# Banded token transformer, causal layer and expert-choice mixture of experts

A Trainium2 kernel in raw Bass, and a series of changes to it. Each change is traced through the code, then its result is given.

The kernel embeds the tokens, runs `L` layers of banded attention with a feed-forward part, runs one causal layer with a gate, and then lets each of `E` experts choose `CAP` tokens. In the tower, each half pairs the front part of one turn (projection, stacking, row maxima) with the back part of another, over two streams that each own four PSUM banks. Each head's scores are computed twice: the first pass finds the row maxima, which enter the rows of `qT` from `DC` up as two BF16 parts, and the second pass gives transposed scores that the Scalar engine exponentiates into the slots of `pT`. Semaphores per stage and stream order the engines, and `Phase` turns a turn's index into the count to wait for.

## The inputs

The reference program's inputs, by name, type and shape:

~~~text
x: int32 [32, 256]
mask_BS_i1_0: int32 [32, 256]
L0_tok_emb_word: float32 [8000, 192]
L0_tok_emb_pos: float32 [1024, 192]
L0_tok_emb_ln_s: float32 [192]
L0_tok_emb_ln_b: float32 [192]
L0_tok_Wq: float32 [4, 192, 192]
L0_tok_bq: float32 [4, 192]
L0_tok_Wk: float32 [4, 192, 192]
L0_tok_bk: float32 [4, 192]
L0_tok_Wv: float32 [4, 192, 192]
L0_tok_bv: float32 [4, 192]
L0_tok_Wo: float32 [4, 192, 192]
L0_tok_bo: float32 [4, 192]
L0_tok_ln1_s: float32 [4, 192]
L0_tok_ln1_b: float32 [4, 192]
L0_tok_W1: float32 [4, 192, 768]
L0_tok_b1: float32 [4, 768]
L0_tok_W2: float32 [4, 768, 192]
L0_tok_b2: float32 [4, 192]
L0_tok_ln2_s: float32 [4, 192]
L0_tok_ln2_b: float32 [4, 192]
L0_attn_W_attn: float32 [192, 576]
L0_attn_b_attn: float32 [576]
L0_attn_W_proj: float32 [192, 192]
L0_attn_b_proj: float32 [192]
L0_ffn_gate_weight: float32 [16, 192]
L0_ffn_Wg: float32 [16, 768, 192]
L0_ffn_Wu: float32 [16, 768, 192]
L0_ffn_Wd: float32 [16, 192, 768]
L0_ffn_Ws_g: float32 [384, 192]
L0_ffn_Ws_u: float32 [384, 192]
L0_ffn_Ws_d: float32 [192, 384]
~~~

## The kernel

This version passes the check below. Parts that the changes do not touch are left out, as marked.

~~~python
import numpy as np
import concourse.bass as bass
from concourse import mybir
from collections import namedtuple
from contextlib import ExitStack
F32 = mybir.dt.float32
BF16 = mybir.dt.bfloat16
I32 = mybir.dt.int32
ALU = mybir.AluOpType
ACT = mybir.ActivationFunctionType
AX = mybir.AxisListType.X
P = 128
D = 192
DC = 96
NH = 12
DH = 16
S = 256
W = 64
T = S // P
FF = 768
FC = FF // P
FS = 384
FSC = FS // P
E = 16
NST = 2
SLOTS = 6
STK = P
XROW = D + E
NEG_BAND = -1.0e30
NEG_KEY = -1.0e30
M_FLOOR = -4.0e9
SCALE = 0.25
ST = (0, 1)
BAND_COLS = [(0, 0, 192), (192, 64, 192)]
CAUSAL_Q = [(0, 0, 128), (128, 0, 256)]
CAUSAL_K = [(0, 0, 256), (256, 128, 128)]
SCOLS = 384
TOK_FRONT_LINKS = 5
TOK_BACK_LINKS = 10
CAUSAL_FRONT_LINKS = 9
CAUSAL_BACK_LINKS = 6
Turn = namedtuple("Turn", "s it pair wf wb")
Plan = namedtuple("Plan", "input qk proj v h1 up res stats mean center norm")
TOK_PLAN = Plan(input=1, qk=3, proj=2, v=6, h1=8, up=9, res=1, stats=2, mean=2, center=3, norm=4)
CAUSAL_PLAN = Plan(input=0, qk=1, proj=2, v=12, h1=10, up=12, res=2, stats=3, mean=4, center=5, norm=6)
LAG = 2
def constants():
    def cols(ranges, fn):
        m = np.zeros((P, SCOLS), np.float32)
        for t, (c, f0, w) in enumerate(ranges):
            part = (t * P + np.arange(P))[:, None]
            free = (f0 + np.arange(w))[None, :]
            m[:, c:c + w] = fn(part, free)
        return m
    band = lambda a, b: np.where(np.abs(a - b) <= W, 0.0, NEG_BAND)
    masks = np.stack([
        cols(BAND_COLS, band),
        cols(BAND_COLS, band),
        cols(CAUSAL_Q, lambda q, k: np.where(k <= q, 0.0, NEG_BAND)),
# ... lines 60 to 87 left out
def wait_apart(eng, sem, value, held, held_value):
    eng.lower_val(value)
    eng.wait_ge(held, held_value)
    eng.wait_ge(sem, value)
class Semaphores:
    def __init__(self, nc):
        self.nc, self.all = nc, []
    def __call__(self, name):
        self.all.append(self.nc.alloc_semaphore(name))
        return self.all[-1]
    def lift(self, sems):
        for s in sems:
            self.nc.sync.sem_inc(s, 1)
        self.nc.all_engine_barrier()
    def close(self):
        self.nc.clear_and_free_semaphores(self.all)
        self.nc.all_engine_barrier()
        self.all = []
class Phase:
    def __init__(self, sems, counts, tag, lifted):
        self.n, self.lifted = counts, lifted
        self.sem = {k: [sems(f"{tag}_{k}{s}") for s in ST] for k in counts}
        sems.lift([x for k in lifted for x in self.sem[k]])
    def value(self, key, it, k=None):
        n = self.n[key]
        return it * n + ((n if k is None else k) + (key in self.lifted))
    def wait(self, eng, key, s, it, k=None):
        assert k != 0 or key in self.lifted, key
        eng.wait_ge(self.sem[key][s], self.value(key, it, k))
    def wait_apart(self, eng, key, s, it, k, held, held_value):
        wait_apart(eng, self.sem[key][s], self.value(key, it, k), held, held_value)
    def inc(self, ins, key, s):
        ins.then_inc(self.sem[key][s], 16 if key in ("h_in", "am_in", "h_st", "x_st", "y_st", "s_st") else 1)
def build(nc, a, out, B, L, V):
    ctx = ExitStack()
    with ctx:
        N = B * S
        NT = N // P
        PAIRS = B // NST
        NIT = L * PAIRS
        CAP = N // E * 2
        hbuf = nc.dram_tensor("hbuf", [(L + 1) * N + NST * S, D], F32, kind="Internal").ap()
        xs = nc.dram_tensor("xs", [N, XROW], F32, kind="Internal").ap()
        sd = nc.dram_tensor("sd", [E, N], F32, kind="Internal").ap()
        am_d = nc.dram_tensor("am_d", [B + NST, S], F32, kind="Internal").ap()
        ids_d = nc.dram_tensor("ids_d", [E, CAP], I32, kind="Internal").ap()
# ... lines 134 to 137 left out
def embed(nc, a, hbuf, am_d, B, V, HROWS):
    N = B * S
    NT = N // P
    G = 4
    STEPS = NT // G
    PAST = 2
    MASK_LINKS = 15
    with ExitStack() as ctx:
        sb = lambda name, shape, dt: ctx.enter_context(nc.sbuf_tensor("emb_" + name, shape, dt))
# ... lines 147 to 161 left out
        PADW = S + 2 * W
# ... lines 163 to 170 left out
        def _(sp):
            sp.dma_start(ids_raw[:], a["x"].rearrange("b (t p) -> p (b t)", p=P), allow_slow_non_contiguous=True).then_inc(in_sem, 16)
            sp.dma_start(pos[:], a["emb_pos"].rearrange("(t p) d -> p t d", p=P)).then_inc(row_sem, 16)
            sp.dma_start(lnw[:], a["emb_ln"].to_broadcast([P, 2 * D])).then_inc(row_sem, 16)
# ... lines 175 to 207 left out
            def link(ins):
                n[0] += 1
                ins.then_inc(chain, 1)
                dve.wait_ge(chain, n[0])
# ... lines 212 to 261 left out
def tower(nc, a, hbuf, am_d, xs, sd, out, B, L):
    N = B * S
    NT = N // P
    PAIRS = B // NST
    NIT = L * PAIRS
    with ExitStack() as ctx:
        sb = lambda name, shape, dt: ctx.enter_context(nc.sbuf_tensor(name, shape, dt))
        sbs = lambda name, shape, dt: [sb(f"{name}{s}", shape, dt) for s in ST]
        sem = Semaphores(nc)
        bank = [[ctx.enter_context(nc.psum_tensor(f"bank{s}{i}", [P, 512], F32)) for i in range(4)] for s in ST]
        wqkv = sb("wqkv", [DC, 2, 3 * D], F32)
        wo = sb("wo", [DC, 2, D], F32)
        w1 = sb("w1", [DC, 2, FF], F32)
        w2 = sb("w2", [P, FC, D], F32)
        vecf = sb("vecf", [P, 4 * D], F32)
        vec = sb("vec", [P, 5 * D], F32)
        b1 = sb("b1", [P, FC], F32)
        BO = 3 * D
        L1S, L1B, B2, L2S, L2B = (i * D for i in range(5))
        wide = lambda at: vec[:, at:at + D].unsqueeze(1).to_broadcast([P, T, D])
        eye = sb("eye", [P, P], F32)
        eyeb = sb("eyeb", [P, P], BF16)
        maskf = sb("maskf", [P, 4, SCOLS], F32)
        maskb = sb("maskb", [P, 4, SCOLS], BF16)
        window = sb("window", [P, T, S], F32)
        rope = sb("rope", [P, T, 3, DH], F32)
        kb_i = sb("kb_i", [P, NT], I32)
        kb = sb("kb", [P, NT + 2 * NST * T], F32)
        amc = sb("amc", [P, NT], F32)
        half = sb("half", [P, T], F32)
        hcur = sbs("hcur", [P, T, D], F32)
        hT = sbs("hT", [DC, 2, S], F32)
        qk = sbs("qk", [P, T, 2, NH, DH], F32)
        rem = sbs("rem", [P, T, 2, NH, DH], F32)
        vaug = sbs("vaug", [P, T, NH, 32], F32)
        stack = sbs("stack", [P, T, 2, NH, STK], BF16)
        qT = sbs("qT", [P, NH, S], BF16)
        kT = sbs("kT", [P, NH, S], BF16)
        mx = sbs("mx", [P, T, NH], F32)
        mrow = sbs("mrow", [P, T, NH, 32], BF16)
        NPT = 8
        pT = sbs("pT", [P, NPT, SCOLS], F32)
        amb = sbs("amb", [P, S], F32)
        wam = sbs("wam", [P, T, S], F32)
        den = sbs("den", [P, T, NH], F32)
        att = sbs("att", [P, T, D], F32)
        resid = sbs("resid", [P, T, D], F32)
        h1 = sbs("h1", [P, T, D], F32)
        hout = sbs("hout", [P, T, D], F32)
        stt = sbs("stt", [P, T, 6], F32)
        mv = sbs("mv", [P, T, 2], F32)
        ve = sbs("ve", [P, T], F32)
        rstd = sbs("rstd", [P, T], F32)
        gw = sb("gw", [DC, 2, E], F32)
        xr = sbs("xr", [P, T, XROW], F32)
        sig = sbs("sig", [P, T, E], F32)
        sT = sbs("sT", [E, S], F32)
        w_front, w_back = sem("w_front"), sem("w_back")
        c_in, c_ok, kb_ok, half_ok = sem("c_in"), sem("c_ok"), sem("kb_ok"), sem("half_ok")
        common = dict(
            h_in=16, hT_ps=1, hT=1, qk_ps=2, v_ps=1, qk=2, v=1, stk=1, fill=6, ev_v=3, ev_s=3,
            sc1=NH, mx=NH, m=1, mT_ps=3, mT=3, sc2=NH, p=NH, pv=NH, ot=1, otT_ps=2, att=1,
            aT_ps=1, aT=1, wo_ps=1, var1=1, rstd1=1, h1=1, h1T_ps=1, h1T=1)
        ctx.callback(sem.close)
# ... lines 326 to 330 left out
        flat_pT = lambda s: pT[s][:].rearrange("p a b -> p (a b)")
        def pe_transposes(src, dst):
            for c in range(2):
                for t in range(T):
                    last = nc.tensor.transpose(dst[0:DC, c * S + t * P:c * S + (t + 1) * P],
                                               src[:, t, c * DC:(c + 1) * DC], eye[:])
            return last
        def pe_qk(ph, pe, F, t):
            s = F.s
            if t == 0:
                ph.wait(pe, "hT", s, F.it)
                if F.wf is not None:
                    pe.wait_ge(w_front, F.wf)
            for c in range(2):
                last = nc.tensor.matmul(bank[s][1 + t][:, 0:2 * D], hT[s][:, c, t * P:(t + 1) * P],
                                        wqkv[:, c, 0:2 * D], start=(c == 0), stop=(c == 1))
            ph.inc(last, "qk_ps", s)
        def pe_v(ph, pe, F):
            s = F.s
            for t in range(T):
                for c in range(2):
                    last = nc.tensor.matmul(bank[s][3][:, t * D:(t + 1) * D], hT[s][:, c, t * P:(t + 1) * P],
                                            wqkv[:, c, 2 * D:3 * D], start=(c == 0), stop=(c == 1))
            ph.inc(last, "v_ps", s)
        def pe_fill(ph, pe, F, f, bank3_key):
# ... lines 356 to 359 left out
                ph.wait(pe, bank3_key, s, F.it, 0)
            if f == 4:
                ph.wait(pe, "ev_v", s, F.it, 1)
            if f == 5:
                ph.wait(pe, "ev_s", s, F.it, 1)
            dst = bank[s][f % 4][:].bitcast(BF16)
            side, h0 = f // 3, (f % 3) * 4
            for j in range(4):
                for t in range(T):
                    last = nc.tensor.transpose(dst[:, j * S + t * P:j * S + (t + 1) * P],
                                               stack[s][:, t, side, h0 + j, :], eyeb[:])
            ph.inc(last, "fill", s)
        def pe_scores1(ph, pe, F, h, masks, qcols):
            s = F.s
            if h == 0:
                ph.wait(pe, "ev_v", s, F.it)
                ph.wait(pe, "ev_s", s, F.it)
            if h >= 3:
                ph.wait(pe, "mx", s, F.it, h - 2)
            dst = bank[s][h % 3]
            nc.tensor.matmul(dst[:, 0:SCOLS], eyeb[:], maskb[:, masks, :], start=True, stop=False)
            for t, (c0, f0, w) in enumerate(qcols):
                last = nc.tensor.matmul(dst[:, c0:c0 + w], qT[s][:, h, t * P:(t + 1) * P],
                                        kT[s][:, h, f0:f0 + w], start=False, stop=(t == T - 1))
            ph.inc(last, "sc1", s)
        def pe_maxima(ph, pe, F):
            s = F.s
            ph.wait(pe, "m", s, F.it)
            for f in range(3):
                dst = bank[s][f][:].bitcast(BF16)
                for j in range(4):
                    for t in range(T):
                        last = nc.tensor.transpose(dst[DC:P, j * S + t * P:j * S + (t + 1) * P],
                                                   mrow[s][:, t, f * 4 + j, :], eyeb[:], tile_position=(0, DC))
                ph.inc(last, "mT_ps", s)
        def pe_scores2(ph, pe, K, h, masks, kcols):
            s = K.s
            if h == 0:
                ph.wait(pe, "mT", s, K.it)
            if h >= 2:
                ph.wait(pe, "p", s, K.it, h - 1)
            dst = bank[s][h % 2]
            nc.tensor.matmul(dst[:, 0:SCOLS], eyeb[:], maskb[:, masks + 1, :], start=True, stop=False)
            for t, (c0, f0, w) in enumerate(kcols):
                last = nc.tensor.matmul(dst[:, c0:c0 + w], kT[s][:, h, t * P:(t + 1) * P],
                                        qT[s][:, h, f0:f0 + w], start=False, stop=(t == T - 1))
            ph.inc(last, "sc2", s)
        def pe_products(ph, pe, K, g, kcols):
            s = K.s
            if g == 0:
                ph.wait(pe, "v", s, K.it)
            ph.wait(pe, "p", s, K.it, 4 * g + 4)
            dst = bank[s][2 + g // 2]
            at = (g % 2) * S
            (_, _, w0), (c1, f1, w1_) = kcols
            parts = [(0, 0, 0, w0), (1, c1, f1, w0 - f1), (1, c1 + w0 - f1, w0, f1 + w1_ - w0)]
            parts = [part for part in parts if part[3]]
            for n, (t, c0, f0, w) in enumerate(parts):
                for j in range(4):
                    last = nc.tensor.matmul(dst[32 * j:32 * j + 32, at + f0:at + f0 + w],
                                            vaug[s][:, t, 4 * g + j, :], pT[s][:, (4 * g + j) % NPT, c0:c0 + w],
                                            start=(n == 0), stop=(n == len(parts) - 1), tile_position=(0, 32 * j))
                    if n == len(parts) - 1:
                        ph.inc(last, "pv", s)
        def pe_unkept(ph, pe, K):
            s = K.s
            ph.wait(pe, "wam", s, K.it)
            for t in range(T):
                for k in range(T):
                    last = nc.tensor.matmul(
                        bank[s][0][:, t * D:(t + 1) * D], wam[s][:, k, t * P:(t + 1) * P],
                        vaug[s][:, k, :, 0:DH], start=(k == 0), stop=(k == T - 1))
            ph.inc(last, "u_ps", s)
        def pe_output(ph, pe, K):
            s = K.s
            oT = qk[s][:].rearrange("p t s h d -> p (t s h d)")
            ph.wait(pe, "ot", s, K.it)
            for t in range(T):
                for g in range(3):
                    last = nc.tensor.transpose(bank[s][1 + t][:, g * P:(g + 1) * P],
                                               oT[:, g * S + t * P:g * S + (t + 1) * P], eye[:])
                ph.inc(last, "otT_ps", s)
        def pe_att_T(ph, pe, K):
            ph.wait(pe, "att", K.s, K.it)
            ph.inc(pe_transposes(att[K.s], bank[K.s][3]), "aT_ps", K.s)
        def pe_project(ph, pe, K):
            s = K.s
            ph.wait(pe, "aT", s, K.it)
            if K.wb is not None:
                pe.wait_ge(w_back, K.wb)
            for t in range(T):
# ... lines 451 to 453 left out
            ph.inc(last, "wo_ps", s)
        def pe_h1_T(ph, pe, K, src):
            ph.wait(pe, "h1", K.s, K.it)
            ph.inc(pe_transposes(src[K.s], bank[K.s][3]), "h1T_ps", K.s)
# ... lines 458 to 467 left out
        def pe_down(ph, pe, K):
            s = K.s
            for t in range(T):
                for f in range(FC):
                    if t == 0 and f in (0, FC - 2, FC - 1):
                        ph.wait(pe, "g", s, K.it, max(FC - 2, f + 1))
                    last = nc.tensor.matmul(bank[s][3][:, t * D:(t + 1) * D],
                                            flat_pT(s)[:, f * S + t * P:f * S + (t + 1) * P], w2[:, f, :],
                                            start=(f == 0), stop=(f == FC - 1))
            ph.inc(last, "w2_ps", s)
# ... lines 478 to 507 left out
        def tensor_half(ph, pe, F, K):
            causal = ph is not tok
            qcols, kcols, masks = (CAUSAL_Q, CAUSAL_K, 2) if causal else (BAND_COLS, BAND_COLS, 0)
            plan, up = (CAUSAL_PLAN, pe_shared_up) if causal else (TOK_PLAN, pe_up)
            for h in range(NH + LAG):
                if K and h < NH:
                    pe_scores2(ph, pe, K, h, masks, kcols)
                if F and h == plan.input:
                    if causal:
                        ph.wait(pe, "sT", F.s, F.it, 0)
                    ph.wait(pe, "x0" if causal else "h_in", F.s, F.it)
                    ph.inc(pe_transposes((h1 if causal else hcur)[F.s], bank[F.s][0]), "hT_ps", F.s)
                if F and h in (plan.qk, plan.qk + 1):
                    pe_qk(ph, pe, F, h - plan.qk)
                if K and h >= 3 + LAG and (h - 3 - LAG) % 4 == 0:
                    pe_products(ph, pe, K, (h - 3 - LAG) // 4, kcols)
            for f in range(6):
                if K and f == 2:
                    pe_output(ph, pe, K)
                if K and not causal and f == 5:
                    pe_unkept(ph, pe, K)
                if F:
                    pe_fill(ph, pe, F, f, "y" if causal else "r2")
            for h in range(NH):
                if K and h == 0:
                    pe_att_T(ph, pe, K)
                if K and h == plan.proj:
                    pe_project(ph, pe, K)
                if F and h == plan.v:
                    pe_v(ph, pe, F)
                if K and h == plan.h1:
                    pe_h1_T(ph, pe, K, xr if causal else h1)
                if K and h >= plan.up:
                    up(ph, pe, K, h - plan.up)
                if F:
                    pe_scores1(ph, pe, F, h, masks, qcols)
            if F and plan.v == NH:
                pe_v(ph, pe, F)
            if K:
                for f in range(NH - plan.up, FSC if causal else FC):
                    up(ph, pe, K, f)
            if F:
                pe_maxima(ph, pe, F)
            if K:
                (pe_shared_down if causal else pe_down)(ph, pe, K)
        def scalar_half(ph, act, F, K):
            causal = ph is not tok
            plan = CAUSAL_PLAN if causal else TOK_PLAN
            for h in range(NH):
                if K:
                    s = K.s
                    ph.wait(act, "sc2", s, K.it, h + 1)
                    if h >= NPT:
                        ph.wait(act, "pv", s, K.it, h - NPT + 1)
                    ph.inc(nc.scalar.activation(pT[s][:, h % NPT, :], bank[s][h % 2][:, 0:SCOLS], ACT.Exp,
                                                scale=SCALE), "p", s)
                if F and h == plan.input:
                    ph.wait(act, "hT_ps", F.s, F.it)
                    ph.inc(nc.scalar.copy(hT[F.s][:], bank[F.s][0][0:DC, :]), "hT", F.s)
            if K:
                oT = qk[K.s][:].rearrange("p t s h d -> p (t s h d)")
                ph.wait(act, "pv", K.s, K.it)
                nc.scalar.copy(oT[:, 0:2 * S], bank[K.s][2][:])
                ph.inc(nc.scalar.copy(oT[:, 2 * S:3 * S], bank[K.s][3][:, 0:S]), "ot", K.s)
# ... lines 572 to 602 left out
            def __init__(self, ph, dve, turn, key):
                self.ph, self.dve, self.key, self.s, self.k = ph, dve, key, turn.s, 0
                self.base = turn.it * ph.n[key]
            def link(self, fn):
                if self.k:
                    self.wait()
                self.inc(fn())
            def inc(self, ins):
                self.k += 1
                ins.then_inc(self.ph.sem[self.key][self.s], 1)
            def wait(self):
                self.dve.wait_ge(self.ph.sem[self.key][self.s], self.base + self.k)
            def wait_apart(self, held, held_value):
                wait_apart(self.dve, self.ph.sem[self.key][self.s], self.base + self.k, held, held_value)
            def end(self):
                assert self.k == self.ph.n[self.key], (self.key, self.k)
        def norm_stats(ch, x):
            nc.vector.bn_stats(stt[ch.s][:, 0, :], x[:, 0, :])
            ch.inc(nc.vector.bn_stats(stt[ch.s][:, 1, :], x[:, 1, :]))
        def norm_mean(ch):
            s = ch.s
            ch.wait_apart(c_ok, 9)
            nc.vector.bn_aggr(mv[s][:, 0, :], stt[s][:, 0, :])
            ch.inc(nc.vector.bn_aggr(mv[s][:, 1, :], stt[s][:, 1, :]))
        def norm_var(ch, key, eps):
            s = ch.s
            ch.wait()
            ch.ph.inc(nc.vector.tensor_scalar(ve[s][:], mv[s][:, :, 1], eps, None, ALU.add), key, s)
        def norm_scale(ch, it, x, dst, key, done=None):
            s = ch.s
            ch.ph.wait(ch.dve, key, s, it)
            for t in range(T):
                last = nc.vector.tensor_scalar(dst[:, t, :], x[:, t, :], mv[s][:, t, 0:1],
                                               rstd[s][:, t:t + 1], ALU.subtract, ALU.mult)
            ch.inc(last) if done is None else ch.ph.inc(last, done, s)
        def norm_center(ch, x, scale):
            s = ch.s
            for t in range(T):
                last = nc.vector.scalar_tensor_tensor(x[:, t, :], x[:, t, :], mv[s][:, t, 0:1], vec[:, scale:scale + D],
                                                      ALU.subtract, ALU.mult)
            ch.inc(last)
        def norm_finish(ch, it, x, key, shift, done):
            s = ch.s
            ch.ph.wait(ch.dve, key, s, it)
            ch.wait()
            for t in range(T):
                last = nc.vector.scalar_tensor_tensor(x[:, t, :], x[:, t, :], rstd[s][:, t:t + 1], vec[:, shift:shift + D],
                                                      ALU.mult, ALU.add)
            ch.ph.inc(last, done, s)
# ... lines 652 to 667 left out
        def rotary(eng, step, s, t):
# ... lines 669 to 676 left out
            step(lambda: eng.tensor_tensor(
                heads(qk), heads(qk), rope[:, t, 0, :].unsqueeze(1).to_broadcast([P, 2 * NH, DH]), ALU.mult))
            step(lambda: eng.tensor_tensor(heads(qk), heads(qk), heads(rem), ALU.add))
        def dve_stack(ph, dve, ch, F, kbcol):
            s = F.s
            flat = lambda x: x[:].rearrange("p t s h d -> p (t s h) d")
            sl = lambda i: stack[s][:].rearrange("p t s h (m d) -> p (t s h) m d", d=DH)[:, :, i, :]
            side = lambda w: stack[s][:, :, w].rearrange("p t h (m d) -> p t h m d", d=DH)
            ph.wait(dve, "qk", s, F.it)
            ch.link(lambda: nc.vector.tensor_copy(sl(0), flat(qk[s])))
# ... lines 687 to 690 left out
            nc.vector.tensor_tensor(side(1)[:, :, :, 4], rem[s][:, :, 1], side(1)[:, :, :, 1], ALU.subtract)
            for w, dst, src in ((0, 2, 0), (0, 4, 0), (0, 3, 1), (1, 3, 0), (1, 5, 0), (1, 2, 1)):
                nc.vector.tensor_copy(side(w)[:, :, :, dst], side(w)[:, :, :, src])
            ph.inc(nc.vector.tensor_copy(stack[s][:, :, 1, :, DC], kbcol.unsqueeze(2).to_broadcast([P, T, NH])),
                   "stk", s)
        def dve_fill(ph, dve, F, f):
            s = F.s
            dst = (qT if f < 3 else kT)[s][:, (f % 3) * 4:(f % 3) * 4 + 4, :]
            ph.wait(dve, "fill", s, F.it, f + 1)
            ph.inc(nc.vector.tensor_copy(dst, bank[s][f % 4][:].bitcast(BF16)), "ev_v", s)
        def dve_row_max(ph, dve, F, h, qcols):
            s = F.s
            ph.wait(dve, "sc1", s, F.it, h + 1)
            src = bank[s][h % 3]
            if qcols is BAND_COLS:
                last = nc.vector.tensor_reduce(mx[s][:, :, h], src[:, 0:SCOLS].rearrange("p (t k) -> p t k", t=T),
                                               AX, ALU.max)
            else:
                for t, (c0, _, w) in enumerate(qcols):
                    last = nc.vector.tensor_reduce(mx[s][:, t, h:h + 1], src[:, c0:c0 + w], AX, ALU.max)
            ph.inc(last, "mx", s)
        def dve_maxima(ph, dve, ch, F):
            s = F.s
            ph.wait(dve, "mx", s, F.it)
            ch.inc(nc.vector.tensor_scalar(mx[s][:], mx[s][:], M_FLOOR, None, ALU.max))
            ch.link(lambda: nc.vector.tensor_copy(mrow[s][:, :, :, 1], mx[s][:]))
            ch.wait()
            ph.inc(nc.vector.tensor_tensor(mrow[s][:, :, :, 2], mx[s][:], mrow[s][:, :, :, 1], ALU.subtract), "m", s)
            ch.end()
        def dve_maxima_rows(ph, dve, F):
            for f in range(3):
                ph.wait(dve, "mT_ps", F.s, F.it, f + 1)
                ph.inc(nc.vector.tensor_copy(qT[F.s][DC:P, f * 4:f * 4 + 4, :], bank[F.s][f][DC:P, :].bitcast(BF16)),
                       "mT", F.s)
        def o_tokens(s, t):
            return bank[s][1 + t][:, 0:SCOLS].rearrange("p (h d) -> p h d", d=32)
        def dve_sums(ph, dve, ch, K, am):
            s = K.s
            ph.wait(dve, "otT_ps", s, K.it)
            for t in range(T):
                if am is not None:
                    last = nc.vector.tensor_scalar(den[s][:, t], o_tokens(s, t)[:, :, DH], am[:, t:t + 1], None, ALU.add)
                else:
# ... lines 734 to 748 left out
        def dve_add_unkept(ph, dve, ch, K):
            s = K.s
            ch.wait()
            ph.wait(dve, "u_ps", s, K.it)
            ph.inc(nc.vector.tensor_tensor(flat_tok(att[s]), flat_tok(att[s]), bank[s][0][:, 0:2 * D], ALU.add), "att", s)
        def input_norm_begin(ph, dve, turn):
            ch = Chain(ph, dve, turn, "nl")
            ph.wait(dve, "h_in", turn.s, turn.it)
            norm_stats(ch, hcur[turn.s])
            norm_mean(ch)
            norm_var(ch, "var0", 1e-5)
            ch.end()
        def input_norm_end(ph, dve, turn):
            norm_scale(Chain(ph, dve, turn, "nl"), turn.it, hcur[turn.s], h1[turn.s], "rstd0", "x0")
# ... lines 763 to 858 left out
        def input_rstd(ph, pool, s, it):
            ph.wait(pool, "var0", s, it)
            ph.inc(nc.gpsimd.tensor_tensor(rstd[s][:], ve[s][:], half[:], ALU.pow), "rstd0", s)
# ... lines 862 to 906 left out
            half_of(ph, eng, None, Turn(1, last, last, None, None))
        def setup_dve(dve):
            dve.wait_ge(c_in, 16 * 6)
            nc.vector.tensor_copy(eyeb[:], eye[:]).then_inc(c_ok, 1)
            nc.vector.tensor_copy(maskb[:], maskf[:]).then_inc(c_ok, 1)
            nc.vector.memset(kb[:, NT:], 0.0).then_inc(c_ok, 1)
            nc.vector.tensor_scalar(kb[:, 0:NT], kb_i[:], 0, -NEG_KEY, ALU.is_gt, ALU.mult).then_inc(kb_ok, 1)
            dve.wait_ge(kb_ok, 1)
            nc.vector.tensor_scalar(kb[:, 0:NT], kb[:, 0:NT], NEG_KEY, None, ALU.add).then_inc(c_ok, 1)
            for s in ST:
                nc.vector.memset(vaug[s][:], 0.0)
                nc.vector.memset(mrow[s][:], 0.0)
                nc.vector.memset(stack[s][:, :, :, :, DC:], 0.0).then_inc(kb_ok, 1)
            dve.wait_ge(kb_ok, 3)
            for s in ST:
                nc.vector.memset(vaug[s][:, :, :, DH:DH + 1], 1.0)
                nc.vector.memset(mrow[s][:, :, :, 0:1], 1.0)
                nc.vector.memset(stack[s][:, :, 0, :, DC:DC + 1], 1.0)
                nc.vector.memset(stack[s][:, :, 1, :, DC + 1:DC + 3], -1.0).then_inc(c_ok, 1)
            nc.vector.memset(ve[0][:], 1.0).then_inc(c_ok, 1)
            nc.vector.memset(ve[1][:], 1.0).then_inc(c_ok, 1)
            nc.vector.memset(rstd[0][:], 1.0).then_inc(c_ok, 1)
            dve.wait_ge(c_ok, 9)
        with nc.Block() as block:
            @block.sync
            def _(sp):
                sp.dma_start(eye[:], a["c_eye"]).then_inc(c_in, 16)
                sp.dma_start(maskf[:], a["c_masks"].rearrange("m p c -> p m c")).then_inc(c_in, 16)
                sp.dma_start(window[:], a["c_window"]).then_inc(c_in, 16)
                sp.dma_start(rope[:], a["c_rope"]).then_inc(c_in, 16)
                sp.dma_start(kb_i[:], a["mask"].rearrange("b (t p) -> p (b t)", p=P), allow_slow_non_contiguous=True).then_inc(c_in, 16)
                sp.dma_start(amc[:], am_d[0:B, :].rearrange("b (t p) -> p (b t)", p=P), allow_slow_non_contiguous=True).then_inc(c_in, 16)
                def load_h(it_in, s):
                    rows = hbuf[bass.ds(it_in * (NST * S) + s * S, S), :]
                    tok.inc(sp.dma_start(hcur[s][:], rows.rearrange("(t p) d -> p t d", p=P)), "h_in", s)
                def load_am(pair, s):
                    tok.inc(sp.dma_start(amb[s][:], am_d[bass.ds(pair * NST + s, 1), :].to_broadcast([P, S])), "am_in", s)
                def loads(F):
                    s = F.s
                    tok.wait_apart(sp, "hb", s, F.it, 1, c_in, 96)
                    tok.wait(sp, "hT_ps", s, F.it)
                    tok.wait_apart(sp, "h_st", s, F.it, 0, c_in, 96)
                    load_h(F.it + 1, s)
                    tok.wait_apart(sp, "wam", s, F.it, None, c_in, 96)
                    load_am(F.pair + 1, s)
                def store(K):
                    s = K.s
                    tok.wait_apart(sp, "h2", s, K.it, None, c_in, 96)
                    rows = hbuf[bass.ds((K.it + PAIRS) * (NST * S) + s * S, S), :]
                    tok.inc(sp.dma_start(rows.rearrange("(t p) d -> p t d", p=P), hout[s][:]), "h_st", s)
                def load_front(l):
                    sp.dma_start(wqkv[:], a["wqkv"][bass.ds(l, 1)].rearrange("o p c n -> (o p) c n")).then_inc(w_front, 16)
                    sp.dma_start(vecf[:], a["vec"][bass.ds(l, 1), 0:4 * D].to_broadcast([P, 4 * D])).then_inc(w_front, 16)
                def load_back(l):
                    for dst, key in ((wo, "wo"), (w1, "w1"), (w2, "w2")):
                        sp.dma_start(dst[:], a[key][bass.ds(l, 1)].rearrange("o p c n -> (o p) c n")).then_inc(w_back, 16)
                    sp.dma_start(vec[:], a["vec"][bass.ds(l, 1), 4 * D:9 * D].to_broadcast([P, 5 * D])).then_inc(w_back, 16)
                    sp.dma_start(b1[:], a["b1"][bass.ds(l, 1)].rearrange("o p n -> (o p) n")).then_inc(w_back, 16)
                load_front(0)
                for s in ST:
                    load_h(0, s)
                    load_am(0, s)
                load_back(0)
                loads(Turn(0, 0, 0, None, None))
                with sp.Fori(0, L) as l:
                    with sp.Fori(0, PAIRS - 1) as i:
                        it = l * PAIRS + i
                        loads(Turn(1, it, i, None, None))
                        store(Turn(0, it, i, None, None))
                        loads(Turn(0, it + 1, i + 1, None, None))
                        store(Turn(1, it, i, None, None))
# ... lines 978 to 993 left out
            def _(pool):
                nc.gpsimd.memset(half[:], -0.5).then_inc(half_ok, 1)
                pool.wait_ge(half_ok, 1)
                pool.wait_ge(c_ok, 9)
                token_layers(pool, pool_half)
            @block.scalar
            def _(act):
                token_layers(act, scalar_half)
            @block.vector
            def _(dve):
                setup_dve(dve)
                token_layers(dve, vector_half)
            @block.tensor
            def _(pe):
                pe.wait_ge(c_ok, 9)
                token_layers(pe, tensor_half)
        layer_sems.close()
# ... lines 1011 to 1015 left out
        with nc.Block() as block:
            @block.sync
            def _(sp):
                sp.dma_start(gw[:], a["gw"]).then_inc(c_in, 16)
                def load_h(i, s):
                    rows = hbuf[bass.ds(i * (NST * S) + (L * N + s * S), S), :]
                    car.inc(sp.dma_start(hcur[s][:], rows.rearrange("(t p) d -> p t d", p=P)), "h_in", s)
                def sync_half(ph, sp, F, K):
# ... lines 1024 to 1028 left out
                    if K:
# ... lines 1030 to 1032 left out
                        ph.inc(sp.dma_start(xs[rows, :].rearrange("(t p) d -> p t d", p=P), xr[s][:]), "x_st", s)
                        ph.wait_apart(sp, "sT", s, K.it, None, c_in, 16 * 7)
                        ph.inc(sp.dma_start(sd[:, rows], sT[s][:]), "s_st", s)
                        ph.wait(sp, "y", s, K.it)
# ... lines 1037 to 1044 left out
            def _(pool):
                for s in ST:
                    input_rstd(car, pool, s, 0)
                causal_layer(pool, pool_half, car)
            @block.scalar
            def _(act):
                act.wait_ge(c_in, 16 * 7)
                causal_layer(act, scalar_half, car)
            @block.vector
            def _(dve):
                dve.wait_ge(c_in, 16 * 7)
                for s in ST:
                    input_norm_begin(car, dve, Turn(s, 0, 0, None, None))
                    input_norm_end(car, dve, Turn(s, 0, 0, None, None))
                causal_layer(dve, vector_half, car)
            @block.tensor
            def _(pe):
                pe.wait_ge(c_in, 16 * 7)
                causal_layer(pe, tensor_half, car)
def choose(nc, a, sd, ids_d, N, CAP):
    SEG = P // E
    LEN = N // SEG
    NBLK = LEN // P
    NTILE = SEG * NBLK
    HI = CAP // 32
    with ExitStack() as ctx:
        sb = lambda name, shape, dt: ctx.enter_context(nc.sbuf_tensor("sel_" + name, shape, dt))
# ... lines 1072 to 1100 left out
        ps_cnt = ctx.enter_context(nc.psum_tensor("ps_cnt", [P, 512], F32))
        ps_tr = [ctx.enter_context(nc.psum_tensor(f"ps_tr{u}", [P, 512], F32)) for u in range(2)]
        ps_id = [ctx.enter_context(nc.psum_tensor(f"ps_id{u}", [P, 512], F32)) for u in range(2)]
# ... lines 1104 to 1128 left out
        def _(dve):
# ... lines 1130 to 1135 left out
            with dve.Fori(0, 30) as k:
# ... lines 1137 to 1145 left out
                nc.vector.scalar_tensor_tensor(out=thr[:], in0=cand[:], scalar=flag[:], in1=thr[:],
                                               op0=ALU.mult, op1=ALU.max).then_inc(thr_ok, 1)
            dve.wait_ge(thr_ok, 31)
            n = [0]
            def link(ins):
                n[0] += 1
                ins.then_inc(chain, 1)
                dve.wait_ge(chain, n[0])
# ... lines 1154 to 1174 left out
            for w in range(2):
                for c in range(NBLK // 4 if NBLK >= 4 else 1):
# ... lines 1177 to 1179 left out
                    nc.vector.tensor_copy(hlT[:, w, c * 4:c * 4 + nb, :].rearrange("p c r -> p (c r)"),
                                          ps_tr[k % 2][:, 0:nb * P]).then_inc(hlT_ok, 1)
            dve.wait_ge(hlT_ok, 2 * max(NBLK // 4, 1))
            def tables(i):
                for u in range(2):
# ... lines 1185 to 1219 left out
        def _(pool):
            with pool.Fori(0, E // 2) as i:
                pool.wait_ge(oc[0], i + 1)
                nc.gpsimd.tensor_tensor(oh_lo[0][:, :, 1, :], oh_lo[0][:, :, 0, :],
                                        tileb[:].unsqueeze(2).to_broadcast([P, NTILE, 32]), ALU.mult).then_inc(by_tile, 1)
        @block.tensor
        def _(pe):
            pe.wait_ge(tab_in, 16 * 8)
            with pe.Fori(0, 30) as k:
                pe.wait_ge(cnt_ok, k + 1)
                nc.tensor.matmul(ps_cnt[:, 0:1], same[:], cnt[:], start=True, stop=True).then_inc(tot_ok, 1)
            pe.wait_ge(blk_in, 1)
            pe.wait_ge(chain, 2)
            pe.wait_ge(thr_ok, 31)
            nc.tensor.matmul(ps_cnt[:, 0:1], same[:], cnts[:, 0:1], start=True, stop=True)
            nc.tensor.matmul(ps_cnt[:, 1:2], before[:], cnts[:, 1:2], start=True, stop=True).then_inc(blk_out, 1)
            pe.wait_ge(blk_in, 2)
            nc.tensor.matmul(ps_cnt[:, 2:3], before[:], cnts[:, 3:4], start=True, stop=True).then_inc(blk_out, 1)
            pe.wait_ge(hl_ok, 1)
            nf = max(NBLK // 4, 1)
# ... lines 1240 to 1259 left out
def experts(nc, a, xs, ids_d, out, N, CAP):
    G = CAP // P
    HALF = 512
    NHALF = CAP // HALF
    y_out = out.rearrange("b s d -> (b s) d")
    U = (0, 1)
    with ExitStack() as ctx:
        sb = lambda name, shape, dt: ctx.enter_context(nc.sbuf_tensor("exp_" + name, shape, dt))
# ... lines 1268 to 1278 left out
        ps_x = [ctx.enter_context(nc.psum_tensor(f"ps_x{i}", [P, 512], F32)) for i in range(2)]
        ps_g = [ctx.enter_context(nc.psum_tensor(f"ps_g{i}", [P, 512], F32)) for i in range(2)]
        ps_u = [ctx.enter_context(nc.psum_tensor(f"ps_u{i}", [P, 512], F32)) for i in range(2)]
        ps_y = [ctx.enter_context(nc.psum_tensor(f"ps_y{i}", [P, 512], F32)) for i in range(2)]
# ... lines 1283 to 1289 left out
        NX = G // 2
        NF = NHALF * FC
# ... lines 1292 to 1297 left out
            def load(e, u):
                one = bass.ds(e, 1)
                sp.dma_start(idx[u][:], ids_d[one, :].rearrange("o (p g) -> (o p) g", g=G)).then_inc(i_in[u], 16)
                for dst, key in ((wg, "ewg"), (wu, "ewu"), (wd, "ewd")):
                    sp.dma_start(dst[u][:], a[key][one].rearrange("o p c n -> (o p) c n")).then_inc(w_in[u], 16)
# ... lines 1303 to 1311 left out
            def gather(i, u):
                wait_apart(pool, i_in[u], i * 16 + 16, eye_in, 16)
                for g in range(G):
                    pool.indirect_dma_start(xg[u][:, g, :], None, xs,
                                            bass.IndirectOffsetOnAxis(ap=idx[u][:, g:g + 1], axis=0)
                                            ).then_inc(g_in[u], 16)
# ... lines 1318 to 1338 left out
        def _(act):
            def read_xT(e):
                for k in range(1, NX, 2):
                    act.wait_ge(xT_ps, e * NX + k + 1)
                    nc.scalar.copy(xT[:, :, k * 2 * P:(k + 1) * 2 * P], ps_x[k % 2][0:DC, :].rearrange("p (c n) -> p c n", c=2)
                                   ).then_inc(xT_s, 1)
            def gates(e):
                for k in range(NF):
                    act.wait_ge(gu_ps, e * NF + k + 1)
                    act.wait_ge(hid_ok, e * NF + max(k, 1))
                    nc.scalar.activation(sg[k % 2][:], ps_g[k % 2][:], ACT.Silu).then_inc(sg_ok, 1)
            read_xT(0)
# ... lines 1351 to 1358 left out
        def _(dve):
            def read_xT(e):
                for k in range(0, NX, 2):
                    dve.wait_ge(xT_ps, e * NX + k + 1)
                    nc.vector.tensor_copy(xT[:, :, k * 2 * P:(k + 1) * 2 * P],
                                          ps_x[k % 2][0:DC, :].rearrange("p (c n) -> p c n", c=2)).then_inc(xT_v, 1)
            def hidden(e):
                for k in range(NF):
                    dve.wait_ge(sg_ok, e * NF + k + 1)
                    nc.vector.tensor_tensor(hid[:, k // FC, k % FC, :], sg[k % 2][:], ps_u[k % 2][:], ALU.mult
                                            ).then_inc(hid_ok, 1)
# ... lines 1370 to 1389 left out
        def _(pe):
# ... lines 1391 to 1401 left out
            def gate_up(i, u):
# ... lines 1403 to 1406 left out
                for k in range(NF):
                    n0, f = (k // FC) * HALF, k % FC
                    pe.wait_ge(hid_ok, e * NF + max(k, 1))
                    for w, dst in ((wg, ps_g), (wu, ps_u)):
                        for c in range(2):
# ... lines 1412 to 1414 left out
            def down(i, u):
                e = i * 2 + u
                pe.wait_ge(hid_ok, e * NF + (NF + 1))
                for k in range(NX):
                    pe.wait_ge(y_ok, e * NX + max(k, 1))
                    for j in range(2):
                        g = 2 * k + j
# ... lines 1422 to 1441 left out
def kernel(**inputs):
# ... lines 1443 to 1446 left out
    B = g["x"].shape[0]
    L = tok["Wq"].shape[0]
    V = tok["emb_word"].shape[0]
# ... lines 1450 to 1472 left out
    for name, v in arrays.items():
        v = np.ascontiguousarray(v)
        feed[f"in_{name}"] = v
        aps[name] = nc.dram_tensor(f"in_{name}", list(v.shape), mybir.dt.from_np(v.dtype), kind="ExternalInput").ap()
    out = nc.dram_tensor("out", [B, S, D], F32, kind="ExternalOutput").ap()
# ... lines 1478 to 1481 left out
~~~

## The check

Each version is built for the chip and then run in the instruction-level simulator with its race detector on. The run must end, and the outputs must be finite and agree with the reference within bounds. A version can fail by a data race (a PSUM bank conflict among them), a semaphore race, a deadlock, NaN or inf, wrong values, a read of memory that it has not written, or a refusal by the build. The simulator fills memory that was never written with NaN and refuses most reads of bytes that still belong to an earlier tile.

## Change 1, to the kernel above

~~~diff
--- before.py
+++ after.py
@@ -377,10 +377,9 @@
             if h >= 3:
                 ph.wait(pe, "mx", s, F.it, h - 2)
             dst = bank[s][h % 3]
-            nc.tensor.matmul(dst[:, 0:SCOLS], eyeb[:], maskb[:, masks, :], start=True, stop=False)
             for t, (c0, f0, w) in enumerate(qcols):
                 last = nc.tensor.matmul(dst[:, c0:c0 + w], qT[s][:, h, t * P:(t + 1) * P],
-                                        kT[s][:, h, f0:f0 + w], start=False, stop=(t == T - 1))
+                                        kT[s][:, h, f0:f0 + w], start=(t == 0), stop=(t == T - 1))
             ph.inc(last, "sc1", s)
         def pe_maxima(ph, pe, F):
             s = F.s
@@ -916,7 +915,7 @@
             for s in ST:
                 nc.vector.memset(vaug[s][:], 0.0)
                 nc.vector.memset(mrow[s][:], 0.0)
-                nc.vector.memset(stack[s][:, :, :, :, DC:], 0.0).then_inc(kb_ok, 1)
+                nc.vector.memset(stack[s][:], 0.0).then_inc(kb_ok, 1)
             dve.wait_ge(kb_ok, 3)
             for s in ST:
                 nc.vector.memset(vaug[s][:, :, :, DH:DH + 1], 1.0)
@@ -962,6 +961,10 @@
                         sp.dma_start(dst[:], a[key][bass.ds(l, 1)].rearrange("o p c n -> (o p) c n")).then_inc(w_back, 16)
                     sp.dma_start(vec[:], a["vec"][bass.ds(l, 1), 4 * D:9 * D].to_broadcast([P, 5 * D])).then_inc(w_back, 16)
                     sp.dma_start(b1[:], a["b1"][bass.ds(l, 1)].rearrange("o p n -> (o p) n")).then_inc(w_back, 16)
+                sp.wait_ge(c_ok, 9)
+                for t in range(T):
+                    sp.dma_start_transpose(qT[0][:, :, t * P:(t + 1) * P], stack[0][:, t, 0].rearrange("p h k -> p (h k)")).then_inc(c_in, 16)
+                sp.wait_ge(c_in, 16*8)
                 load_front(0)
                 for s in ST:
                     load_h(0, s)
~~~

The change drops the mask matmul from `pe_scores1`, zeroes all of `stack`, and adds two start-up DMA transposes from `stack[0]` into `qT[0]`, counted on `c_in`. Two things are to be checked: whether the row maximum over unmasked scores stays close enough to each row's allowed maximum for the softmax, and whether `c_in` at 16 * 7 proves in the causal block that `gw` has landed.

`pe_scores2` still adds `maskb[:, masks + 1, :]`, so a masked key's exponential is 0. Only the shift changes. `mx` enters `qT` through `mrow`, one value per query and head, and the ones column at `DH` of `vaug` gives the row's sum the same factor as its products. The larger maximum cannot overflow. In a row with an allowed key the sum vanishes only with a gap of about 87 / 0.25 = 348 score units or more, which dot products over `DH = 16` of projected, normalised rows do not reach unless the weights are very large. `am`, which `dve_sums` adds unscaled, must be 0 in such a row, since the kernel above would otherwise not give a softmax there. The quotient holds.

Six loads and two transposes bring `c_in` to 128, so 16 * 7 = 112 passes before `gw` is loaded; that count proves nothing. `h_in` does. `gw` spans 96 partitions and `hcur` 128, so both DMAs use all 16 engines. The Trainium skill, "DMA: Bandwidth & Descriptors", states that an increment lands only after its engine's earlier writes. `load_h` follows `gw` on one queue, and `input_norm_begin` waits for `h_in` before `x0`, which precedes a stream's first causal matmul.

The transposes read a fully written `stack[0]` after `c_ok` 9 and end before `load_h(0, s)`.

Verdict: it passes the check.

Result: the version passed the check.

## Change 2, to the kernel above

~~~diff
--- before.py
+++ after.py
@@ -28,6 +28,7 @@
 XROW = D + E
 NEG_BAND = -1.0e30
 NEG_KEY = -1.0e30
+NEG_START = -3.0e38
 M_FLOOR = -4.0e9
 SCALE = 0.25
 ST = (0, 1)
@@ -283,6 +284,7 @@
         eyeb = sb("eyeb", [P, P], BF16)
         maskf = sb("maskf", [P, 4, SCOLS], F32)
         maskb = sb("maskb", [P, 4, SCOLS], BF16)
+        spare = sb("spare", [P, T, S], F32)
         window = sb("window", [P, T, S], F32)
         rope = sb("rope", [P, T, 3, DH], F32)
         kb_i = sb("kb_i", [P, NT], I32)
@@ -299,7 +301,7 @@
         kT = sbs("kT", [P, NH, S], BF16)
         mx = sbs("mx", [P, T, NH], F32)
         mrow = sbs("mrow", [P, T, NH, 32], BF16)
-        NPT = 8
+        NPT = 4
         pT = sbs("pT", [P, NPT, SCOLS], F32)
         amb = sbs("amb", [P, S], F32)
         wam = sbs("wam", [P, T, S], F32)
@@ -369,7 +371,7 @@
                     last = nc.tensor.transpose(dst[:, j * S + t * P:j * S + (t + 1) * P],
                                                stack[s][:, t, side, h0 + j, :], eyeb[:])
             ph.inc(last, "fill", s)
-        def pe_scores1(ph, pe, F, h, masks, qcols):
+        def pe_scores1(ph, pe, F, h, qcols):
             s = F.s
             if h == 0:
                 ph.wait(pe, "ev_v", s, F.it)
@@ -377,10 +379,9 @@
             if h >= 3:
                 ph.wait(pe, "mx", s, F.it, h - 2)
             dst = bank[s][h % 3]
-            nc.tensor.matmul(dst[:, 0:SCOLS], eyeb[:], maskb[:, masks, :], start=True, stop=False)
             for t, (c0, f0, w) in enumerate(qcols):
                 last = nc.tensor.matmul(dst[:, c0:c0 + w], qT[s][:, h, t * P:(t + 1) * P],
-                                        kT[s][:, h, f0:f0 + w], start=False, stop=(t == T - 1))
+                                        kT[s][:, h, f0:f0 + w], start=(t == 0), stop=(t == T - 1))
             ph.inc(last, "sc1", s)
         def pe_maxima(ph, pe, F):
             s = F.s
@@ -404,23 +405,22 @@
                 last = nc.tensor.matmul(dst[:, c0:c0 + w], kT[s][:, h, t * P:(t + 1) * P],
                                         qT[s][:, h, f0:f0 + w], start=False, stop=(t == T - 1))
             ph.inc(last, "sc2", s)
-        def pe_products(ph, pe, K, g, kcols):
+        def pe_product(ph, pe, K, h, kcols):
             s = K.s
-            if g == 0:
+            if h == 0:
                 ph.wait(pe, "v", s, K.it)
-            ph.wait(pe, "p", s, K.it, 4 * g + 4)
+            ph.wait(pe, "p", s, K.it, h + 1)
+            g, j = h // 4, h % 4
             dst = bank[s][2 + g // 2]
             at = (g % 2) * S
             (_, _, w0), (c1, f1, w1_) = kcols
             parts = [(0, 0, 0, w0), (1, c1, f1, w0 - f1), (1, c1 + w0 - f1, w0, f1 + w1_ - w0)]
             parts = [part for part in parts if part[3]]
             for n, (t, c0, f0, w) in enumerate(parts):
-                for j in range(4):
-                    last = nc.tensor.matmul(dst[32 * j:32 * j + 32, at + f0:at + f0 + w],
-                                            vaug[s][:, t, 4 * g + j, :], pT[s][:, (4 * g + j) % NPT, c0:c0 + w],
-                                            start=(n == 0), stop=(n == len(parts) - 1), tile_position=(0, 32 * j))
-                    if n == len(parts) - 1:
-                        ph.inc(last, "pv", s)
+                last = nc.tensor.matmul(dst[32 * j:32 * j + 32, at + f0:at + f0 + w],
+                                        vaug[s][:, t, h, :], pT[s][:, h % NPT, c0:c0 + w],
+                                        start=(n == 0), stop=(n == len(parts) - 1), tile_position=(0, 32 * j))
+            ph.inc(last, "pv", s)
         def pe_unkept(ph, pe, K):
             s = K.s
             ph.wait(pe, "wam", s, K.it)
@@ -519,8 +519,8 @@
                     ph.inc(pe_transposes((h1 if causal else hcur)[F.s], bank[F.s][0]), "hT_ps", F.s)
                 if F and h in (plan.qk, plan.qk + 1):
                     pe_qk(ph, pe, F, h - plan.qk)
-                if K and h >= 3 + LAG and (h - 3 - LAG) % 4 == 0:
-                    pe_products(ph, pe, K, (h - 3 - LAG) // 4, kcols)
+                if K and h >= LAG:
+                    pe_product(ph, pe, K, h - LAG, kcols)
             for f in range(6):
                 if K and f == 2:
                     pe_output(ph, pe, K)
@@ -540,7 +540,7 @@
                 if K and h >= plan.up:
                     up(ph, pe, K, h - plan.up)
                 if F:
-                    pe_scores1(ph, pe, F, h, masks, qcols)
+                    pe_scores1(ph, pe, F, h, qcols)
             if F and plan.v == NH:
                 pe_v(ph, pe, F)
             if K:
@@ -702,12 +702,10 @@
             s = F.s
             ph.wait(dve, "sc1", s, F.it, h + 1)
             src = bank[s][h % 3]
-            if qcols is BAND_COLS:
-                last = nc.vector.tensor_reduce(mx[s][:, :, h], src[:, 0:SCOLS].rearrange("p (t k) -> p t k", t=T),
-                                               AX, ALU.max)
-            else:
-                for t, (c0, _, w) in enumerate(qcols):
-                    last = nc.vector.tensor_reduce(mx[s][:, t, h:h + 1], src[:, c0:c0 + w], AX, ALU.max)
+            masks = 0 if qcols is BAND_COLS else 2
+            for t, (c0, _, w) in enumerate(qcols):
+                last = nc.vector.tensor_tensor_reduce(spare[:, t, 0:w], src[:, c0:c0 + w], maskf[:, masks, c0:c0 + w],
+                                                      1.0, NEG_START, ALU.add, ALU.max, mx[s][:, t, h:h + 1])
             ph.inc(last, "mx", s)
         def dve_maxima(ph, dve, ch, F):
             s = F.s
~~~

The change moves the first-pass mask from a matmul to a `tensor_tensor_reduce` that writes `spare`, halves `NPT`, and issues products one head at a time. Two things are to be checked: whether successive writes to the one `spare` buffer, across heads and streams, are ordered by a wait, and whether `pv` and `p` protect each of the four `pT` slots until its reader finishes.

Head h writes `spare[:, 0, 0:w]` and `spare[:, 1, 0:w]`; the head is not in the address, so all twelve heads share these bytes. Before head 1 `dve_row_max` waits only for `sc1`, at 2 in the first turn. The Tensor engine raises it, and `pe_scores1` waits for `mx` only under `if h >= 3:`, so heads 0, 1 and 2 fill banks 0, 1 and 2 without regard to any reduction of that turn. No wait therefore stands between head 0's write of `spare[:, 0, 0:192]` and head 1's write of the same bytes. The Trainium skill, "VectorE: DVE Perf Modes", says that the drain between two operations is not a data-visibility fence, and the race detector demands a wait or an explicit drain. The chip would not be harmed: the diff never reads `spare`, and `mx` has a column per head.

In `pT`, head h from 4 on waits for `pv` at h - 3, raised by the last matmul of head h - 4, the slot's former owner. That product is issued at step h - 2 and waits for `p` at h - 3. The slots hold; the unordered writes of `spare` are a data race.

Verdict: it fails with a data race.

Result: the version failed with a data race.

~~~text
RaceCondition: Single-core race (core 0)
WRITE(spare) without proper synchronization with prior op WRITE(spare) which is DVE instruction #352, but this WRITE is only synchronized with DVE instructions through #351.
Prior Instruction I-1626 : DVE TENSOR_TENSOR_REDUCE_ADD_MAX wait:S[t_sc10]>=1 out=[dt.float32@spare_set:[[512, 128], [1, 192]], dt.float32@mx0_set:[[24, 128], [1, 1]]] in=[dt.float32@bank00_set:[[512, 128], [1, 192]], dt.float32@maskf_set:[[1536, 128], [1, 192]], -300000000000000000000000000000000000000, 1] isa_opcode=174 verify=True op_name=TENSOR_TENSOR_REDUCE_ADD_MAX rd1_en=True subdim=0 shape=CustomDveShape.TTSS imm2=0.0 row=1 perf_max=0 stateful=False 
[cut]
~~~

## Change 3, to the kernel above

~~~diff
--- before.py
+++ after.py
@@ -299,7 +299,7 @@
         kT = sbs("kT", [P, NH, S], BF16)
         mx = sbs("mx", [P, T, NH], F32)
         mrow = sbs("mrow", [P, T, NH, 32], BF16)
-        NPT = 8
+        NPT = 4
         pT = sbs("pT", [P, NPT, SCOLS], F32)
         amb = sbs("amb", [P, S], F32)
         wam = sbs("wam", [P, T, S], F32)
@@ -377,10 +377,9 @@
             if h >= 3:
                 ph.wait(pe, "mx", s, F.it, h - 2)
             dst = bank[s][h % 3]
-            nc.tensor.matmul(dst[:, 0:SCOLS], eyeb[:], maskb[:, masks, :], start=True, stop=False)
             for t, (c0, f0, w) in enumerate(qcols):
                 last = nc.tensor.matmul(dst[:, c0:c0 + w], qT[s][:, h, t * P:(t + 1) * P],
-                                        kT[s][:, h, f0:f0 + w], start=False, stop=(t == T - 1))
+                                        kT[s][:, h, f0:f0 + w], start=(t == 0), stop=(t == T - 1))
             ph.inc(last, "sc1", s)
         def pe_maxima(ph, pe, F):
             s = F.s
@@ -404,20 +403,20 @@
                 last = nc.tensor.matmul(dst[:, c0:c0 + w], kT[s][:, h, t * P:(t + 1) * P],
                                         qT[s][:, h, f0:f0 + w], start=False, stop=(t == T - 1))
             ph.inc(last, "sc2", s)
-        def pe_products(ph, pe, K, g, kcols):
+        def pe_products(ph, pe, K, h0, kcols):
             s = K.s
-            if g == 0:
+            if h0 == 0:
                 ph.wait(pe, "v", s, K.it)
-            ph.wait(pe, "p", s, K.it, 4 * g + 4)
-            dst = bank[s][2 + g // 2]
-            at = (g % 2) * S
+            ph.wait(pe, "p", s, K.it, h0 + 2)
             (_, _, w0), (c1, f1, w1_) = kcols
             parts = [(0, 0, 0, w0), (1, c1, f1, w0 - f1), (1, c1 + w0 - f1, w0, f1 + w1_ - w0)]
             parts = [part for part in parts if part[3]]
             for n, (t, c0, f0, w) in enumerate(parts):
-                for j in range(4):
-                    last = nc.tensor.matmul(dst[32 * j:32 * j + 32, at + f0:at + f0 + w],
-                                            vaug[s][:, t, 4 * g + j, :], pT[s][:, (4 * g + j) % NPT, c0:c0 + w],
+                for h in (h0, h0 + 1):
+                    g, j = h // 4, h % 4
+                    at = (g % 2) * S
+                    last = nc.tensor.matmul(bank[s][2 + g // 2][32 * j:32 * j + 32, at + f0:at + f0 + w],
+                                            vaug[s][:, t, h, :], pT[s][:, h % NPT, c0:c0 + w],
                                             start=(n == 0), stop=(n == len(parts) - 1), tile_position=(0, 32 * j))
                     if n == len(parts) - 1:
                         ph.inc(last, "pv", s)
@@ -519,8 +518,8 @@
                     ph.inc(pe_transposes((h1 if causal else hcur)[F.s], bank[F.s][0]), "hT_ps", F.s)
                 if F and h in (plan.qk, plan.qk + 1):
                     pe_qk(ph, pe, F, h - plan.qk)
-                if K and h >= 3 + LAG and (h - 3 - LAG) % 4 == 0:
-                    pe_products(ph, pe, K, (h - 3 - LAG) // 4, kcols)
+                if K and h >= LAG and h % 2 == 1:
+                    pe_products(ph, pe, K, h - 1 - LAG, kcols)
             for f in range(6):
                 if K and f == 2:
                     pe_output(ph, pe, K)
~~~

The change halves `NPT` to 4, issues `pe_products` for pairs of heads, and removes the mask matmul from `pe_scores1`. Two things are to be checked: whether the `p` and `pv` waits let pairs of heads share four `pT` slots without overwrite or deadlock, and whether a row maximum that includes masked positions leaves the softmax sums nonzero and accurate.

Head h fills slot h % 4. From head 4 on, `scalar_half` waits for `pv` at h - 3. A pair raises `pv` on the last matmul of h0 and then of h0 + 1, and matmuls complete in program order, so that count means head h - 4 has been read. Pairs leave at steps 3, 5, ..., 13 with h0 = 0, 2, ..., 10. Pair h0 waits for `p` at h0 + 2, whose last exponential needs `pv` at h0 - 2, supplied at step h0 - 1. `pe_scores2` at step q waits for `p` at q - 1, whose exponential needs `pv` at q - 5, supplied by step q - 3. Every wait points backwards, so no circle closes. Four slots are 1536 columns, exactly `FC` * `S`.

The second pass keeps its mask, so masked keys still give 0. The wider maximum shifts all keys of a query alike, and the ones column of `vaug` shifts the sum with the products. It is never smaller, so nothing overflows; in a row with an allowed key the sum vanishes only at a gap of about 348 score units or more, which dot products over 16 entries of projected, normalised rows do not reach unless the weights are very large. `am`, which `dve_sums` adds unscaled, must be 0 in such a row, or the kernel above would not give a softmax there.

Verdict: it passes the check.

Result: the version passed the check.

## Change 4, on top of change 3

~~~diff
--- before.py
+++ after.py
@@ -283,6 +283,7 @@
         eyeb = sb("eyeb", [P, P], BF16)
         maskf = sb("maskf", [P, 4, SCOLS], F32)
         maskb = sb("maskb", [P, 4, SCOLS], BF16)
+        spare = sb("spare", [P, NH, SCOLS], BF16)
         window = sb("window", [P, T, S], F32)
         rope = sb("rope", [P, T, 3, DH], F32)
         kb_i = sb("kb_i", [P, NT], I32)
@@ -377,9 +378,10 @@
             if h >= 3:
                 ph.wait(pe, "mx", s, F.it, h - 2)
             dst = bank[s][h % 3]
+            nc.tensor.matmul(dst[:, 0:SCOLS], eyeb[:], maskb[:, masks, :], start=True, stop=False)
             for t, (c0, f0, w) in enumerate(qcols):
                 last = nc.tensor.matmul(dst[:, c0:c0 + w], qT[s][:, h, t * P:(t + 1) * P],
-                                        kT[s][:, h, f0:f0 + w], start=(t == 0), stop=(t == T - 1))
+                                        kT[s][:, h, f0:f0 + w], start=False, stop=(t == T - 1))
             ph.inc(last, "sc1", s)
         def pe_maxima(ph, pe, F):
             s = F.s
~~~

The change restores the mask matmul in `pe_scores1` and allocates a BF16 buffer `spare` that nothing shown uses, keeping four `pT` slots and paired products. Two things are to be checked: whether the smaller `pT` still holds every column that `flat_pT` addresses in `pe_down`, and whether the `pv` wait in `scalar_half` keeps each `pT` slot intact until its paired product has read it.

`pT` is `[P, NPT, SCOLS]`, 4 x 384 = 1536 columns per stream. `pe_down` slices `f * S + t * P` to `f * S + (t + 1) * P`; with `f` up to 5 and `t` up to 1 the last slice ends at 5 x 256 + 256 = 1536. Every column it addresses exists. `spare` takes 12 x 384 x 2 = 9216 bytes a partition, while four slots fewer than eight on two streams free 12288, so the allocation fits where eight slots did.

Head h writes slot h % 4, and from head 4 on the Scalar engine waits for `pv` at h - 3. In `pe_products` the last part of a pair raises `pv` for h0 and then for h0 + 1, and matmuls complete in program order, so the count shows that head h - 4 was read. The pair itself waits for `p` at h0 + 2. Its own exponentials need `pv` at h0 - 2, raised by the pair two pairs (four steps) earlier, so no circle closes.

The mask matmul opens each group with `start=True` over 384 columns, and the two score matmuls add into set bits.

Verdict: it passes the check.

Result: the version passed the check.

## Change 5, to the kernel above

~~~diff
--- before.py
+++ after.py
@@ -377,10 +377,9 @@
             if h >= 3:
                 ph.wait(pe, "mx", s, F.it, h - 2)
             dst = bank[s][h % 3]
-            nc.tensor.matmul(dst[:, 0:SCOLS], eyeb[:], maskb[:, masks, :], start=True, stop=False)
             for t, (c0, f0, w) in enumerate(qcols):
                 last = nc.tensor.matmul(dst[:, c0:c0 + w], qT[s][:, h, t * P:(t + 1) * P],
-                                        kT[s][:, h, f0:f0 + w], start=False, stop=(t == T - 1))
+                                        kT[s][:, h, f0:f0 + w], start=(t == 0), stop=(t == T - 1))
             ph.inc(last, "sc1", s)
         def pe_maxima(ph, pe, F):
             s = F.s
~~~

The change removes the mask matmul from `pe_scores1` and lets the first score matmul of each head open the accumulation group. Two things are to be checked: whether the second matmul, with `start=False`, overwrites rather than adds to old data in its columns of the bank, and whether maxima over unmasked scores in `mx` give outputs within the bounds.

The first score matmul of a head covers columns 0 to 191 (0 to 127 in the causal layer) on all 128 partitions with `start=True`. The Trainium skill, "PSUM — Partial Sum Buffer", states that this clears the written bits of the whole 2 KiB bank, and that a later matmul without the flag overwrites where the bit is clear. The second covers columns 192 to 383, or 128 to 383, which the first does not touch. Its bits are clear, so it overwrites, and all 384 columns that `dve_row_max` reads are fresh. From head 3 on, the wait for `mx` at h - 2 shows that the bank's previous scores were read.

`pe_scores2` still adds its mask of -1.0e30, so masked keys contribute 0, also in a row with no allowed key. The wider maximum shifts every key of a query equally, and the ones column of `vaug` scales the sum like the products. Nothing overflows under a larger maximum. In a row with an allowed key, underflow of the sum needs a gap of about 87 / 0.25 = 348 score units or more, which dot products over `DH = 16` of projected, normalised rows do not reach unless the weights are very large. `am`, which `dve_sums` adds unscaled, must be 0 in such a row, or the kernel above would not give a softmax there.

Verdict: it passes the check.

Result: the version passed the check.
